# A change to a kernel

A Trainium2 kernel in Tile for eight cores. Each change is traced through the code before it is run; then its result is given, and at the end why.

## The inputs

From the reference program:

~~~python
kernel_name = 'mk_xattn_ffn_d1_seqx_r4_0c28ee'
~~~

The reference program's inputs, by name, type and shape, before any split over the cores:

~~~text
x: bfloat16 [8, 256, 256]
ctx_1024: bfloat16 [8, 256, 256]
L0_xattn_Wq: bfloat16 [256, 256]
L0_xattn_bq: bfloat16 [256]
L0_xattn_Wk: bfloat16 [256, 256]
L0_xattn_bk: bfloat16 [256]
L0_xattn_Wv: bfloat16 [256, 256]
L0_xattn_bv: bfloat16 [256]
L0_xattn_Wo: bfloat16 [256, 256]
L0_xattn_bo: bfloat16 [256]
L0_ffn_Wr: bfloat16 [8, 256]
L0_ffn_W1: bfloat16 [8, 1024, 256]
L0_ffn_b1: bfloat16 [8, 1024]
L0_ffn_W2: bfloat16 [8, 256, 1024]
L0_ffn_b2: bfloat16 [8, 256]
~~~

## The kernel

This version passes the check below.

~~~python
from concourse import mybir
from concourse.masks import make_identity
BF = mybir.dt.bfloat16
F32 = mybir.dt.float32
I32 = mybir.dt.int32
U32 = mybir.dt.uint32
A = mybir.AluOpType
AF = mybir.ActivationFunctionType
AX = mybir.AxisListType
E = mybir.EngineType
SAFE2 = 16.0 * 60.0 * 60.0
ALL = ("core_a", "core_b", "hbm")
def input_shard_spec():
    return {"x": (ALL, None, None), "ctx_1024": (ALL, None, None)}
def kernel(tc, ins, outs):
    nc = tc.nc
    out = outs[0]
    x = ins["x"][0]
    ctx = ins["ctx_1024"][0]
    Wq, Wk, Wv, Wo = (ins[f"L0_xattn_W{c}"][:, :] for c in "qkvo")
    bq, bv, bo = (ins[f"L0_xattn_b{c}"] for c in "qvo")
    Wr = ins["L0_ffn_Wr"][:, :]
    W1, b1 = ins["L0_ffn_W1"], ins["L0_ffn_b1"]
    W2, b2 = ins["L0_ffn_W2"], ins["L0_ffn_b2"]
    V, S, G, T = nc.vector, nc.scalar, nc.gpsimd, nc.tensor
    with (
        tc.sbuf_pool(name="const", bufs=1) as cp,
        tc.sbuf_pool(name="work", bufs=2) as wp,
        tc.psum_pool(name="ps", bufs=1) as pp,
        tc.manual_schedule(engines={E.PE, E.Activation, E.DVE, E.Pool}),
    ):
        BUFS = {"t": 4, "m": 1, "o": 1, "h": 1, "y": 1}
        def ps(tag, shape, dt, name):
            return pp.tile(shape, dt, name=name, tag=tag, bufs=BUFS[tag])
        ctxT = cp.tile([128, 2, 256], BF, name="ctxT")
        WvT = cp.tile([128, 2, 256], BF, name="WvT")
        WoT = cp.tile([128, 2, 256], BF, name="WoT")
        W1T = [cp.tile([128, 2, 1024], BF, name=f"W1T{e}") for e in range(8)]
        W2T = [cp.tile([128, 8, 256], BF, name=f"W2T{e}") for e in range(8)]
        xin = [cp.tile([128, 256], BF, name=f"xin{t}") for t in range(2)]
        Wqn = cp.tile([128, 2, 256], BF, name="Wqn")
        Wkn = cp.tile([128, 2, 256], BF, name="Wkn")
        Wrn = cp.tile([8, 256], BF, name="Wrn")
        b1n = cp.tile([64, 128], BF, name="b1n")
        b2n = cp.tile([8, 256], BF, name="b2n")
        bvB = cp.tile([128, 256], BF, name="bvB")
        boB = cp.tile([128, 256], BF, name="boB")
        bpad = cp.tile([1, 16, 32], BF, name="bpad")
        bcol = cp.tile([128, 4], F32, name="bcol")
        ident = cp.tile([128, 128], BF, name="ident")
        r2 = "(t p) c -> p t c"
        S.dma_start(xin[0][:], x[0:128, :])
        S.dma_start(Wkn[:], Wk.rearrange(r2, p=128))
        S.dma_start(Wqn[:], Wq.rearrange(r2, p=128))
        S.dma_start(bvB[:], bv[:].partition_broadcast(128))
        S.dma_start(boB[:], bo[:].partition_broadcast(128))
        nc.sync.dma_start_transpose(ctxT[:], ctx)
        nc.sync.dma_start_transpose(WvT[:], Wv)
        nc.sync.dma_start_transpose(WoT[:], Wo)
        for e in range(8):
            nc.sync.dma_start_transpose(W1T[e][:], W1[e])
            nc.sync.dma_start_transpose(W2T[e][:], W2[e])
        wz = cp.tile([128, 512], BF, name="wz")
        V.memset(wz[:], 0.0)
        make_identity(nc, ident[:])
        V.memset(bpad[:, :, 16:32], 0.0)
        G.dma_start(bpad[:, :, 0:16], bq[:].rearrange("(o h d) -> o h d", o=1, d=16))
        iota_i = cp.tile([128, 8], I32, name="iota_i")
        G.iota(iota_i[:], pattern=[[1, 8]], base=0, channel_multiplier=0)
        G.dma_start(xin[1][:], x[128:256, :])
        G.dma_start(Wrn[:], Wr)
        G.dma_start(b1n[:], b1[:, :].rearrange("e (t m) -> (e t) m", m=128))
        mhalf = cp.tile([128, 1], F32, name="mhalf")
        V.memset(mhalf[:], -0.5)
        ones = cp.tile([1, 256], BF, name="ones")
        V.memset(ones[:], 1.0)
        WkP = cp.tile([128, 2, 16, 32], BF, name="WkP")
        V.memset(WkP[:, :, :, 16:32], 0.0)
        WqP = cp.tile([128, 2, 16, 32], BF, name="WqP")
        V.memset(WqP[:, :, :, 16:32], 0.0)
        Vaug = cp.tile([128, 2, 16, 17], BF, name="Vaug")
        V.memset(Vaug[:, :, :, 16:17], 1.0)
        colones = cp.tile([128, 1], BF, name="colones")
        V.memset(colones[:], 1.0)
        blk = cp.tile([128, 4], BF, name="blk")
        V.memset(blk[:], 0.0)
        for j in range(4):
            V.memset(blk[32 * j : 32 * j + 32, j : j + 1], 1.0)
        identF = cp.tile([128, 128], F32, name="identF")
        V.tensor_copy(identF[:], ident[:])
        krow = cp.tile([128, 1], F32, name="krow")
        V.tensor_reduce(krow[:], identF[:].rearrange("p (a b) -> p a b", b=32)[:, :, 16], axis=AX.X, op=A.add)
        iota8 = cp.tile([128, 8], F32, name="iota8")
        V.tensor_copy(iota8[:], iota_i[:])
        dz = wp.tile([128, 1], F32, name="dz")
        S.copy(dz[:], mhalf[:])
        wu = ps("h", [128, 512], F32, "wu")
        def warm_pe(n):
            for _ in range(n):
                T.matmul(wu[:], wz[:, 0:128], wz[:], start=True, stop=True)
        warm_pe(7)
        bps = ps("m", [128, 4], F32, "bps")
        for g in range(4):
            T.matmul(bps[:, g : g + 1], bpad[:, 4 * g : 4 * g + 4, :].rearrange("o a b -> o (a b)"), ones[:, 0:1], start=True, stop=True)
        def pad_tr(nat, c, tag):
            p = ps(tag, [128, 2, 128], BF, "pw")
            for o in range(2):
                T.transpose(p[:, o, :], nat[:, o, c * 128 : c * 128 + 128], ident[:])
            return p
        def pad_copy(p, dst, c, eng):
            v = p[:].rearrange("p o (h d) -> p (o h) d", d=16)
            (eng.copy if eng is S else eng.tensor_copy)(dst[:, c, :, 0:16], v)
        def wslice(w, c, g):
            return w[:, c, 4 * g : 4 * g + 4, :].rearrange("p a b -> p (a b)")
        def q_mm(o, t, g):
            for c in range(2):
                T.matmul(o, wslice(WqP, c, g), xnT[t][:, c, :], start=(c == 0), stop=(c == 1))
        def ln_tiles(nm):
            return [wp.tile([128, n], F32, name=f"{p}{nm}") for p, n in (("st", 6), ("mv", 2), ("ve", 1), ("rs", 1))]
        def ln_finish(st, mv, ve, rs):
            V.tensor_scalar(ve[:], mv[:, 1:2], 1e-5, None, op0=A.add)
            G.tensor_tensor(rs[:], ve[:], mhalf[:], op=A.pow)
            return mv, rs
        def ln_stats(src, nm):
            st, mv, ve, rs = ln_tiles(nm)
            V.bn_stats(st[:], src[:])
            V.bn_aggr(mv[:], st[:])
            return ln_finish(st, mv, ve, rs)
        def ln_apply(dst, src, mv, rs):
            V.tensor_scalar(dst[:], src[:], mv[:, 0:1], rs[:, 0:1], op0=A.subtract, op1=A.mult)
        KT = cp.tile([128, 4, 256], BF, name="KT")
        xnT = [cp.tile([128, 2, 128], BF, name=f"xnT{t}") for t in range(2)]
        QT = cp.tile([128, 4, 2, 128], BF, name="QT")
        xn = [cp.tile([128, 256], BF, name=f"xn{t}") for t in range(2)]
        KS = cp.tile([128, 4, 256], BF, name="KS")
        QS = [cp.tile([128, 4, 128], BF, name=f"QS{t}") for t in range(2)]
        def k_mm(gp):
            kp = ps("to"[gp], [128, 2, 256], F32, "kp")
            for i in range(2):
                for c in range(2):
                    T.matmul(kp[:, i, :], wslice(WkP, c, 2 * gp + i), ctxT[:, c, :], start=(c == 0), stop=(c == 1))
            return kp
        def x_tr(t):
            xp = ps("t", [128, 2, 128], BF, "xp")
            for c in range(2):
                T.transpose(xp[:, c, :], xn[t][:, c * 128 : c * 128 + 128], ident[:])
            return xp
        a0 = ln_stats(xin[0], "a0")
        l1 = ln_tiles("a1")
        V.bn_stats(l1[0][:], xin[1][:])
        pk = [pad_tr(Wkn, c, "t") for c in range(2)]
        pq = [pad_tr(Wqn, c, "ty"[c]) for c in range(2)]
        pad_copy(pk[0], WkP, 0, V)
        pad_copy(pk[1], WkP, 1, S)
        V.bn_aggr(l1[1][:], l1[0][:])
        V.tensor_copy(bcol[:], bps[:])
        ln_apply(xn[0], xin[0], *a0)
        a1 = ln_finish(*l1)
        pad_copy(pq[0], WqP, 0, V)
        pad_copy(pq[1], WqP, 1, V)
        xp0 = x_tr(0)
        V.tensor_copy(xnT[0][:], xp0[:])
        k0 = k_mm(0)
        S.activation(KT[:, 0:2, :], k0[:], AF.Identity, bias=krow[:, 0:1])
        def q_half(t, gp, tags="ym"):
            qp = ps(tags[gp], [128, 2, 128], F32, f"qp{gp}")
            for i in range(2):
                q_mm(qp[:, i, :], t, 2 * gp + i)
            V.tensor_tensor(
                QT[:, 2 * gp : 2 * gp + 2, t, :], qp[:], bcol[:, 2 * gp : 2 * gp + 2].unsqueeze(2).to_broadcast([128, 2, 128]), op=A.add
            )
        q_half(0, 0)
        G.tensor_tensor(KS[:, 0:2, :], KT[:, 0:2, :], KT[:, 0:2, :], op=A.mult)
        k1 = k_mm(1)
        q_half(0, 1)
        G.tensor_tensor(QS[0][:], QT[:, :, 0, :], QT[:, :, 0, :], op=A.mult)
        V.tensor_scalar(KT[:, 2:4, :], k1[:], krow[:, 0:1], None, op0=A.add)
        ln_apply(xn[1], xin[1], *a1)
        G.tensor_tensor(KS[:, 2:4, :], KT[:, 2:4, :], KT[:, 2:4, :], op=A.mult)
        PT = cp.tile([128, 16, 2, 2, 128], BF, name="PT")
        Ops = [None, None]
        def sts(t, *ns):
            for n in ns:
                g0, j = 2 * (n // 4), n % 4
                tp = ps("t", [128, 2, 2, 128], F32, "tp")
                r = slice(32 * j, 32 * j + 32)
                for i in range(2):
                    for k in range(2):
                        T.matmul(tp[:, i, k, :], KT[r, g0 + i, k * 128 : k * 128 + 128], QT[r, g0 + i, t, :], start=True, stop=True)
                h0 = 8 * (n // 4) + j
                S.activation(PT[:, h0 : h0 + 5 : 4, :, t, :], tp[:], AF.Exp, scale=0.25)
        def pv(t, *ns, o=None):
            for n in ns:
                h0 = 8 * (n // 4) + n % 4
                for h in (h0, h0 + 4):
                    for k in range(2):
                        T.matmul((o or Ops[t])[:, h, 0:17], PT[:, h, k, t, :], Vaug[:, k, h, :], start=(k == 0), stop=(k == 1))
        def true_max_softmax():
            negI = wp.tile([128, 128], BF, name="negI")
            V.tensor_scalar(negI[:], ident[:], -1.0, None, op0=A.mult)
            stg = wp.tile([128, 2, 4, 128], BF, name="stg")
            V.memset(stg[:], 0.0)
            KD = cp.tile([128, 4, 4, 256], BF, name="KD")
            V.memset(KD[:], 0.0)
            for j in range(4):
                V.tensor_copy(KD[32 * j : 32 * j + 32, :, j, :], KT[32 * j : 32 * j + 32, :, :])
            for t in range(2):
                for g in range(4):
                    for j in (0, 2):
                        sp = ps("t", [128, 2, 256], F32, "sp")
                        T.matmul(sp[:].rearrange("p a b -> p (a b)"), QT[:, g, t, :], KD[:, g, j : j + 2, :].rearrange("p a b -> p (a b)"), start=True, stop=True)
                        V.tensor_reduce(stg[:, t, g, 32 * j + 16 : 32 * j + 49 : 32], sp[:], axis=AX.X, op=A.max)
            qm = wp.tile([128, 4, 2, 128], BF, name="qm")
            for gp in range(2):
                mT = ps("y", [128, 2, 2, 128], F32, "mT")
                for i in range(2):
                    for t in range(2):
                        T.matmul(mT[:, i, t, :], stg[:, t, 2 * gp + i, :], negI[:], start=True, stop=True)
                V.tensor_tensor(qm[:, 2 * gp : 2 * gp + 2, :, :], mT[:], QT[:, 2 * gp : 2 * gp + 2, :, :], op=A.add)
            for h in range(16):
                g, r = h // 4, slice(32 * (h % 4), 32 * (h % 4) + 32)
                tp = ps("t", [128, 2, 256], F32, "tpm")
                for k in range(2):
                    T.matmul(
                        tp[:, k, :], KT[r, g, k * 128 : k * 128 + 128], qm[r, g, :, :].rearrange("p a b -> p (a b)"), start=True, stop=True
                    )
                S.activation(PT[:, h, :, :, :].rearrange("p k t q -> p k (t q)"), tp[:], AF.Exp, scale=0.25)
        WrT = cp.tile([128, 2, 8], BF, name="WrT")
        b1T = cp.tile([128, 64], F32, name="b1T")
        sts(0, 0, 1)
        sts(0, 2, 3)
        vps = [ps("my"[k], [128, 256], F32, "vp") for k in range(2)]
        for k in range(2):
            for c in range(2):
                T.matmul(vps[k][:], ctxT[:, c, k * 128 : k * 128 + 128], WvT[:, c, :], start=(c == 0), stop=(c == 1))
        xp1 = ps("o", [128, 2, 128], BF, "xp1")
        for c in range(2):
            T.transpose(xp1[:, c, :], xn[1][:, c * 128 : c * 128 + 128], ident[:])
        V.tensor_copy(xnT[1][:], xp1[:])
        for k in range(2):
            V.tensor_tensor(
                Vaug[:, k, :, 0:16], vps[k][:].rearrange("p (h d) -> p h d", d=16), bvB[:].rearrange("p (h d) -> p h d", d=16), op=A.add
            )
        xb = [cp.tile([128, 256], F32, name=f"xb{t}") for t in range(2)]
        for t in range(2):
            G.tensor_tensor(xb[t][:], xin[t][:], boB[:], op=A.add)
        sts(0, 4, 5)
        q_half(1, 0, "my")
        q_half(1, 1, "my")
        Ops[0] = ps("o", [128, 16, 32], F32, "Ops0")
        pv(0, 0, 1)
        sts(0, 6, 7)
        wrp = ps("y", [128, 80], BF, "wrp")
        for c in range(2):
            T.transpose(wrp[:, 8 * c : 8 * c + 8], Wrn[:, c * 128 : c * 128 + 128], ident[0:8, 0:8])
        T.transpose(wrp[:, 16:80], b1n[:], ident[0:64, 0:64])
        V.tensor_copy(WrT[:].rearrange("p a b -> p (a b)"), wrp[:, 0:16])
        V.tensor_copy(b1T[:], wrp[:, 16:80])
        V.tensor_tensor(QS[1][:], QT[:, :, 1, :], QT[:, :, 1, :], op=A.mult)
        warm_pe(1)
        pv(0, 2, 3)
        sts(1, 0, 1)
        nrm = ps("m", [128, 4, 4, 4], F32, "nrm")
        for i, (src, w) in enumerate(((KS, 0), (KS, 1), (QS[0], 0), (QS[1], 0))):
            for g in range(4):
                T.matmul(nrm[:, i, g, :], src[:, g, w * 128 : w * 128 + 128], blk[:], start=True, stop=True)
        nm = wp.tile([128, 2], BF, name="nm")
        V.tensor_reduce(nm[:], nrm[:].rearrange("p (a b) g j -> p a (b g j)", a=2), axis=AX.X, op=A.max)
        pv(0, 4, 5)
        sts(1, 2, 3)
        warm_pe(1)
        pv(0, 6, 7)
        G.dma_start(b2n[:], b2[:, :])
        x1 = [cp.tile([128, 256], F32, name=f"x1{t}") for t in range(2)]
        x2 = [cp.tile([128, 256], F32, name=f"x2{t}") for t in range(2)]
        x2T = [cp.tile([128, 2, 128], BF, name=f"x2T{t}") for t in range(2)]
        x2L = [cp.tile([128, 2, 128], BF, name=f"x2L{t}") for t in range(2)]
        wgt = [cp.tile([128, 8], F32, name=f"wgt{t}") for t in range(2)]
        acc = [cp.tile([128, 256], F32, name=f"acc{t}") for t in range(2)]
        OT = [cp.tile([128, 2, 128], BF, name=f"OT{t}") for t in range(2)]
        On = [cp.tile([128, 256], BF, name=f"On{t}") for t in range(2)]
        lb = [ln_tiles(f"b{t}") for t in range(2)]
        def tail_norm(t, o):
            rec = wp.tile([128, 16], F32, name="rec")
            V.reciprocal(rec[:], o[:, :, 16])
            V.tensor_tensor(
                On[t][:].rearrange("p (h d) -> p h d", d=16),
                o[:, :, 0:16],
                rec[:].unsqueeze(2).to_broadcast([128, 16, 16]),
                op=A.mult,
            )
        def tail_tr(t):
            op_ = ps("m", [128, 2, 128], BF, "op_")
            for c in range(2):
                T.transpose(op_[:, c, :], On[t][:, c * 128 : c * 128 + 128], ident[:])
            V.tensor_copy(OT[t][:], op_[:])
        def tail_wo(t):
            xo = ps("m", [128, 256], F32, "xo")
            for c in range(2):
                T.matmul(xo[:], OT[t][:, c, :], WoT[:, c, :], start=(c == 0), stop=(c == 1))
            V.tensor_tensor(x1[t][:], xo[:], xb[t][:], op=A.add)
            st, mv, ve, rs = lb[t]
            V.bn_stats(st[:], x1[t][:])
            V.bn_aggr(mv[:], st[:])
            ln_finish(st, mv, ve, rs)
        box = {}
        def tail_x2(t):
            xp = ps("m", [128, 2, 128], F32, "xp2")
            for c in range(2):
                T.transpose(xp[:, c, :], x2[t][:, c * 128 : c * 128 + 128], identF[:])
            V.tensor_copy(x2T[t][:], xp[:])
            box["xp", t] = xp
        def tail_lo(t):
            V.tensor_tensor(x2L[t][:], box["xp", t][:], x2T[t][:], op=A.subtract)
        def route_a(t):
            lg = ps("m", [128, 8], F32, "lg")
            for i, src in enumerate((x2T[t], x2L[t])):
                for c in range(2):
                    T.matmul(lg[:], src[:, c, :], WrT[:, c, :], start=(i + c == 0), stop=(i + c == 2))
            sc = wp.tile([128, 8], F32, name="sc")
            m8 = wp.tile([128, 8], F32, name="m8")
            i8 = wp.tile([128, 8], U32, name="i8")
            V.tensor_copy(sc[:], lg[:])
            V.max(m8[:], sc[:])
            V.max_index(i8[:], m8[:], sc[:])
            d = wp.tile([128, 1], F32, name="d")
            V.tensor_tensor(d[:], m8[:, 1:2], m8[:, 0:1], op=A.subtract)
            fi = wp.tile([128, 2], F32, name="fi")
            V.tensor_copy(fi[:], i8[:, 0:2])
            return d, fi
        def route_b(t, d, fi):
            th = wp.tile([128, 1], F32, name="th")
            S.activation(th[:], d[:], AF.Tanh, scale=0.5)
            w12 = wp.tile([128, 2], F32, name="w12")
            V.tensor_scalar(w12[:, 0:1], th[:], -0.5, 0.5, op0=A.mult, op1=A.add)
            V.tensor_scalar(w12[:, 1:2], th[:], 0.5, 0.5, op0=A.mult, op1=A.add)
            oh = wp.tile([128, 2, 8], F32, name="oh")
            for k in range(2):
                V.tensor_scalar(oh[:, k, :], iota8[:], fi[:, k : k + 1], w12[:, k : k + 1], op0=A.is_equal, op1=A.mult)
            V.tensor_tensor(wgt[t][:], oh[:, 0, :], oh[:, 1, :], op=A.add)
            wgb = wp.tile([128, 8], BF, name=f"wgb{t}")
            V.tensor_copy(wgb[:], wgt[t][:])
            return wgb
        def route_c(t, wgb):
            wTp = ps("m", [8, 128], BF, "wTp")
            T.transpose(wTp[:], wgb[:], ident[:])
            wT = wp.tile([8, 128], BF, name="wT")
            V.tensor_copy(wT[:], wTp[:])
            return wT
        def route_d(t, wT):
            b2p = ps("m", [128, 256], F32, "b2p")
            T.matmul(b2p[:], wT[:], b2n[:], start=True, stop=True)
            V.tensor_tensor(acc[t][:], b2p[:], x1[t][:], op=A.add)
        nt = ps("y", [1, 2, 128], F32, "nt")
        for i in range(2):
            T.matmul(nt[:, i, :], nm[:, i : i + 1], ident[:], start=True, stop=True)
        n2 = wp.tile([1, 2], F32, name="n2")
        V.tensor_reduce(n2[:], nt[:], axis=AX.X, op=A.max)
        bnd = wp.tile([1, 1], F32, name="bnd")
        G.tensor_tensor(bnd[:], n2[:, 0:1], n2[:, 1:2], op=A.mult)
        flag = wp.tile([1, 1], I32, name="flag")
        G.tensor_scalar(flag[:], bnd[:], SAFE2, None, op0=A.is_gt)
        tail_norm(0, Ops[0])
        sts(1, 4, 5)
        warm_pe(1)
        tail_tr(0)
        sts(1, 6, 7)
        tail_wo(0)
        ln_apply(x2[0], x1[0], lb[0][1], lb[0][3])
        unsafe = nc.values_load(
            flag[0:1, 0:1], engines=[E.PE, E.DVE, E.Activation, E.Pool], skip_runtime_bounds_check_because="a comparison writes 0 or 1"
        )
        with tc.If(unsafe != 0, preferred_fallthrough_block=True):
            true_max_softmax()
            o0 = ps("m", [128, 16, 32], F32, "Ofb")
            pv(0, *range(8), o=o0)
            tail_norm(0, o0)
            tail_tr(0)
            tail_wo(0)
            ln_apply(x2[0], x1[0], lb[0][1], lb[0][3])
        Ops[1] = ps("o", [128, 16, 32], F32, "Ops1")
        pv(1, 0, 1, 2, 3)
        tail_x2(0)
        pv(1, 4, 5, 6, 7)
        tail_norm(1, Ops[1])
        tail_lo(0)
        fin = [cp.tile([128, 256], BF, name=f"fin{t}") for t in range(2)]
        warm = wp.tile([128, 1], F32, name="warm")
        S.activation(warm[:], mhalf[:], AF.Gelu)
        def w1_half(t, e, hT, half):
            ph = ps("t", [128, 4, 128], F32, "ph")
            for i in range(4):
                m = 4 * half + i
                for c in range(2):
                    T.matmul(ph[:, i, :], W1T[e][:, c, m * 128 : m * 128 + 128], x2T[t][:, c, :], start=(c == 0), stop=(c == 1))
            if half == 0:
                for i in range(4):
                    S.activation(hT[:, i, :], ph[:, i, :], AF.Gelu, bias=b1T[:, e * 8 + i : e * 8 + i + 1])
            else:
                hb = wp.tile([128, 4, 128], F32, name="hb")
                V.tensor_tensor(hb[:], ph[:], b1T[:, e * 8 + 4 : e * 8 + 8].unsqueeze(2).to_broadcast([128, 4, 128]), op=A.add)
                S.activation(hT[:, 4:8, :], hb[:], AF.Gelu)
        def w2_mm(t, e, hT):
            py = ps("y", [128, 256], F32, "py")
            for m in range(8):
                T.matmul(py[:], hT[:, m, :], W2T[e][:, m, :], start=(m == 0), stop=(m == 7))
            return py
        def w2_acc(t, e, py, last):
            dst = fin if last else acc
            V.scalar_tensor_tensor(dst[t][:], py[:], wgt[t][:, e : e + 1], acc[t][:], op0=A.mult, op1=A.add)
        def f0():
            box["r0"] = route_a(0)
        def f1():
            box["wgb0"] = route_b(0, *box["r0"])
        def f2():
            tail_tr(1)
        def f3():
            box["wT0"] = route_c(0, box["wgb0"])
        def f4():
            tail_wo(1)
        def f5():
            route_d(0, box["wT0"])
        def f6():
            ln_apply(x2[1], x1[1], lb[1][1], lb[1][3])
        def f7():
            tail_x2(1)
            tail_lo(1)
        def f8():
            box["r1"] = route_a(1)
        def f9():
            box["wgb1"] = route_b(1, *box["r1"])
        def f10():
            box["wT1"] = route_c(1, box["wgb1"])
        def f11():
            route_d(1, box["wT1"])
        side = {
            (0, 0): [f0],
            (0, 1): [f2, f1],
            (0, 2): [],
            (1, 0): [f3, f4],
            (1, 1): [f5],
            (1, 2): [],
            (2, 0): [f6],
            (2, 1): [f7],
            (3, 0): [f8],
            (3, 1): [f9],
            (4, 0): [f10],
            (4, 1): [f11],
        }
        order = [(0, 0), (0, 1), (0, 2), (0, 3), (1, 0), (1, 1), (1, 2), (1, 3), (0, 4), (0, 5), (1, 4), (0, 6), (0, 7), (1, 5), (1, 6), (1, 7)]
        hTs = []
        def run_w2(u):
            t, e = order[u]
            w2_acc(t, e, w2_mm(t, e, hTs[u]), e == 7)
        for u, (t, e) in enumerate(order):
            hTs.append(wp.tile([128, 8, 128], BF, name="hT", bufs=4))
            for half in range(2):
                w1_half(t, e, hTs[u], half)
                for f in side.get((u, half), ()):
                    f()
            if 1 <= u < 14:
                run_w2(u - 1)
        run_w2(13)
        run_w2(14)
        run_w2(15)
        every = [cp.tile([128, 8, 256], BF, name=f"every{t}") for t in range(2)]
        ov = out[:, :, :].rearrange("r (t p) h -> t p r h", p=128)
        for t in range(2):
            G.tensor_copy(every[t][:, 0, 0:8], fin[0][:, 0:8])
        with tc.collective(replica_groups=[list(range(8))], shared_outs=[every[0][:], every[1][:]], sems=2) as cc:
            for t in range(2):
                cc.remote_dma_broadcast_einops(every[t][:], fin[t][:], remote_sem=cc.sems[t], repeat="R p f -> S p R f")
                cc.wait_inc(cc.sems[t], 16, acquire=[every[t][:]])
                nc.sync.dma_start(ov[t], every[t][:])
~~~

## The check

Each version is built for the chip and then run in the instruction-level simulator with its race detector on. The run must end, and the outputs must be finite and agree with the reference within bounds. A version can fail by a data race, a semaphore race, a deadlock, NaN or inf, wrong values, a read of memory that it has not written, or a refusal by the build. The simulator fills memory that was never written with NaN and refuses most reads of bytes that still belong to an earlier tile. Tile gives a tile its slot at its first write; tiles of one tag take their slots in the order in which the code first writes them, while other ready work may be reordered; a deadlock over slots is found when the kernel is built.

## Change 1, to the kernel above

~~~diff
--- before.py
+++ after.py
@@ -44,7 +44,7 @@
         b1n = cp.tile([64, 128], BF, name="b1n")
         b2n = cp.tile([8, 256], BF, name="b2n")
         bvB = cp.tile([128, 256], BF, name="bvB")
-        boB = cp.tile([128, 256], BF, name="boB")
+        bo1 = cp.tile([1, 256], BF, name="bo1")
         bpad = cp.tile([1, 16, 32], BF, name="bpad")
         bcol = cp.tile([128, 4], F32, name="bcol")
         ident = cp.tile([128, 128], BF, name="ident")
@@ -52,15 +52,13 @@
         S.dma_start(xin[0][:], x[0:128, :])
         S.dma_start(Wkn[:], Wk.rearrange(r2, p=128))
         S.dma_start(Wqn[:], Wq.rearrange(r2, p=128))
-        S.dma_start(bvB[:], bv[:].partition_broadcast(128))
-        S.dma_start(boB[:], bo[:].partition_broadcast(128))
         nc.sync.dma_start_transpose(ctxT[:], ctx)
         nc.sync.dma_start_transpose(WvT[:], Wv)
         nc.sync.dma_start_transpose(WoT[:], Wo)
         for e in range(8):
             nc.sync.dma_start_transpose(W1T[e][:], W1[e])
             nc.sync.dma_start_transpose(W2T[e][:], W2[e])
-        wz = cp.tile([128, 512], BF, name="wz")
+        wz = cp.tile([128, 256], BF, name="wz")
         V.memset(wz[:], 0.0)
         make_identity(nc, ident[:])
         V.memset(bpad[:, :, 16:32], 0.0)
@@ -94,11 +92,13 @@
         V.tensor_copy(iota8[:], iota_i[:])
         dz = wp.tile([128, 1], F32, name="dz")
         S.copy(dz[:], mhalf[:])
+        S.dma_start(bvB[:], bv[:].partition_broadcast(128))
+        S.dma_start(bo1[:], bo[:].unsqueeze(0))
         wu = ps("h", [128, 512], F32, "wu")
         def warm_pe(n):
             for _ in range(n):
-                T.matmul(wu[:], wz[:, 0:128], wz[:], start=True, stop=True)
-        warm_pe(7)
+                T.matmul(wu[:, 0:256], wz[:, 0:128], wz[:], start=True, stop=True)
+        warm_pe(14)
         bps = ps("m", [128, 4], F32, "bps")
         for g in range(4):
             T.matmul(bps[:, g : g + 1], bpad[:, 4 * g : 4 * g + 4, :].rearrange("o a b -> o (a b)"), ones[:, 0:1], start=True, stop=True)
@@ -116,16 +116,16 @@
             for c in range(2):
                 T.matmul(o, wslice(WqP, c, g), xnT[t][:, c, :], start=(c == 0), stop=(c == 1))
         def ln_tiles(nm):
-            return [wp.tile([128, n], F32, name=f"{p}{nm}") for p, n in (("st", 6), ("mv", 2), ("ve", 1), ("rs", 1))]
-        def ln_finish(st, mv, ve, rs):
-            V.tensor_scalar(ve[:], mv[:, 1:2], 1e-5, None, op0=A.add)
-            G.tensor_tensor(rs[:], ve[:], mhalf[:], op=A.pow)
+            return [wp.tile([128, n], F32, name=f"{p}{nm}") for p, n in (("st", 6), ("mv", 2), ("rs", 1))]
+        def ln_finish(st, mv, rs):
+            V.tensor_scalar(mv[:, 1:2], mv[:, 1:2], 1e-5, None, op0=A.add)
+            G.tensor_tensor(rs[:], mv[:, 1:2], mhalf[:], op=A.pow)
             return mv, rs
         def ln_stats(src, nm):
-            st, mv, ve, rs = ln_tiles(nm)
+            st, mv, rs = ln_tiles(nm)
             V.bn_stats(st[:], src[:])
             V.bn_aggr(mv[:], st[:])
-            return ln_finish(st, mv, ve, rs)
+            return ln_finish(st, mv, rs)
         def ln_apply(dst, src, mv, rs):
             V.tensor_scalar(dst[:], src[:], mv[:, 0:1], rs[:, 0:1], op0=A.subtract, op1=A.mult)
         KT = cp.tile([128, 4, 256], BF, name="KT")
@@ -233,6 +233,10 @@
         for k in range(2):
             for c in range(2):
                 T.matmul(vps[k][:], ctxT[:, c, k * 128 : k * 128 + 128], WvT[:, c, :], start=(c == 0), stop=(c == 1))
+        for c in range(2):
+            T.matmul(wu[:, 256 + 8 * c : 264 + 8 * c], Wrn[:, c * 128 : c * 128 + 128], ident[0:8, 0:8], start=True, stop=True)
+        T.matmul(wu[:, 272:336], b1n[:], ident[0:64, 0:64], start=True, stop=True)
+        warm_pe(2)
         xp1 = ps("o", [128, 2, 128], BF, "xp1")
         for c in range(2):
             T.transpose(xp1[:, c, :], xn[1][:, c * 128 : c * 128 + 128], ident[:])
@@ -241,35 +245,26 @@
             V.tensor_tensor(
                 Vaug[:, k, :, 0:16], vps[k][:].rearrange("p (h d) -> p h d", d=16), bvB[:].rearrange("p (h d) -> p h d", d=16), op=A.add
             )
-        xb = [cp.tile([128, 256], F32, name=f"xb{t}") for t in range(2)]
-        for t in range(2):
-            G.tensor_tensor(xb[t][:], xin[t][:], boB[:], op=A.add)
         sts(0, 4, 5)
+        warm_pe(2)
+        sts(0, 6, 7)
         q_half(1, 0, "my")
         q_half(1, 1, "my")
+        V.tensor_tensor(QS[1][:], QT[:, :, 1, :], QT[:, :, 1, :], op=A.mult)
         Ops[0] = ps("o", [128, 16, 32], F32, "Ops0")
-        pv(0, 0, 1)
-        sts(0, 6, 7)
-        wrp = ps("y", [128, 80], BF, "wrp")
-        for c in range(2):
-            T.transpose(wrp[:, 8 * c : 8 * c + 8], Wrn[:, c * 128 : c * 128 + 128], ident[0:8, 0:8])
-        T.transpose(wrp[:, 16:80], b1n[:], ident[0:64, 0:64])
-        V.tensor_copy(WrT[:].rearrange("p a b -> p (a b)"), wrp[:, 0:16])
-        V.tensor_copy(b1T[:], wrp[:, 16:80])
-        V.tensor_tensor(QS[1][:], QT[:, :, 1, :], QT[:, :, 1, :], op=A.mult)
+        pv(0, 0, 1, 2, 3)
+        sts(1, 0, 1)
         warm_pe(1)
-        pv(0, 2, 3)
-        sts(1, 0, 1)
+        pv(0, 4, 5)
+        sts(1, 2, 3)
+        pv(0, 6, 7)
         nrm = ps("m", [128, 4, 4, 4], F32, "nrm")
         for i, (src, w) in enumerate(((KS, 0), (KS, 1), (QS[0], 0), (QS[1], 0))):
             for g in range(4):
                 T.matmul(nrm[:, i, g, :], src[:, g, w * 128 : w * 128 + 128], blk[:], start=True, stop=True)
         nm = wp.tile([128, 2], BF, name="nm")
-        V.tensor_reduce(nm[:], nrm[:].rearrange("p (a b) g j -> p a (b g j)", a=2), axis=AX.X, op=A.max)
-        pv(0, 4, 5)
-        sts(1, 2, 3)
-        warm_pe(1)
-        pv(0, 6, 7)
+        V.tensor_copy(WrT[:].rearrange("p a b -> p (a b)"), wu[:, 256:272])
+        V.tensor_copy(b1T[:], wu[:, 272:336])
         G.dma_start(b2n[:], b2[:, :])
         x1 = [cp.tile([128, 256], F32, name=f"x1{t}") for t in range(2)]
         x2 = [cp.tile([128, 256], F32, name=f"x2{t}") for t in range(2)]
@@ -290,22 +285,25 @@
                 op=A.mult,
             )
         def tail_tr(t):
-            op_ = ps("m", [128, 2, 128], BF, "op_")
+            op_ = ps("yo"[t], [128, 2, 128], BF, "op_")
             for c in range(2):
                 T.transpose(op_[:, c, :], On[t][:, c * 128 : c * 128 + 128], ident[:])
             V.tensor_copy(OT[t][:], op_[:])
-        def tail_wo(t):
-            xo = ps("m", [128, 256], F32, "xo")
-            for c in range(2):
-                T.matmul(xo[:], OT[t][:, c, :], WoT[:, c, :], start=(c == 0), stop=(c == 1))
-            V.tensor_tensor(x1[t][:], xo[:], xb[t][:], op=A.add)
-            st, mv, ve, rs = lb[t]
-            V.bn_stats(st[:], x1[t][:])
+        def tail_res(t, xo):
+            T.matmul(xo[:], ident[:], xin[t][:], start=True, stop=False)
+            T.matmul(xo[:], ones[:, 0:128], bo1[:], start=False, stop=False)
+        def tail_wo(t, xo):
+            for c in range(2):
+                T.matmul(xo[:], OT[t][:, c, :], WoT[:, c, :], start=False, stop=(c == 1))
+            st, mv, rs = lb[t]
+            V.bn_stats(st[:], xo[:])
             V.bn_aggr(mv[:], st[:])
-            ln_finish(st, mv, ve, rs)
+            ln_finish(st, mv, rs)
+        def ps_xo():
+            return ps("m", [128, 256], F32, "xo")
         box = {}
         def tail_x2(t):
-            xp = ps("m", [128, 2, 128], F32, "xp2")
+            xp = ps("yo"[t], [128, 2, 128], F32, "xp2")
             for c in range(2):
                 T.transpose(xp[:, c, :], x2[t][:, c * 128 : c * 128 + 128], identF[:])
             V.tensor_copy(x2T[t][:], xp[:])
@@ -351,34 +349,38 @@
             b2p = ps("m", [128, 256], F32, "b2p")
             T.matmul(b2p[:], wT[:], b2n[:], start=True, stop=True)
             V.tensor_tensor(acc[t][:], b2p[:], x1[t][:], op=A.add)
-        nt = ps("y", [1, 2, 128], F32, "nt")
+        tail_norm(0, Ops[0])
+        V.tensor_reduce(nm[:], nrm[:].rearrange("p (a b) g j -> p a (b g j)", a=2), axis=AX.X, op=A.max)
+        sts(1, 4, 5)
+        nt = wu[0:1, 256:512].rearrange("p (a b) -> p a b", a=2)
+        tail_tr(0)
         for i in range(2):
             T.matmul(nt[:, i, :], nm[:, i : i + 1], ident[:], start=True, stop=True)
         n2 = wp.tile([1, 2], F32, name="n2")
-        V.tensor_reduce(n2[:], nt[:], axis=AX.X, op=A.max)
+        V.tensor_reduce(n2[:], nt, axis=AX.X, op=A.max)
         bnd = wp.tile([1, 1], F32, name="bnd")
         G.tensor_tensor(bnd[:], n2[:, 0:1], n2[:, 1:2], op=A.mult)
         flag = wp.tile([1, 1], I32, name="flag")
         G.tensor_scalar(flag[:], bnd[:], SAFE2, None, op0=A.is_gt)
-        tail_norm(0, Ops[0])
-        sts(1, 4, 5)
-        warm_pe(1)
-        tail_tr(0)
+        xo0 = ps_xo()
+        tail_res(0, xo0)
         sts(1, 6, 7)
-        tail_wo(0)
-        ln_apply(x2[0], x1[0], lb[0][1], lb[0][3])
+        tail_wo(0, xo0)
+        warm_pe(2)
         unsafe = nc.values_load(
             flag[0:1, 0:1], engines=[E.PE, E.DVE, E.Activation, E.Pool], skip_runtime_bounds_check_because="a comparison writes 0 or 1"
         )
         with tc.If(unsafe != 0, preferred_fallthrough_block=True):
             true_max_softmax()
-            o0 = ps("m", [128, 16, 32], F32, "Ofb")
+            o0 = ps("t", [128, 16, 32], F32, "Ofb")
             pv(0, *range(8), o=o0)
             tail_norm(0, o0)
             tail_tr(0)
-            tail_wo(0)
-            ln_apply(x2[0], x1[0], lb[0][1], lb[0][3])
+            tail_res(0, xo0)
+            tail_wo(0, xo0)
         Ops[1] = ps("o", [128, 16, 32], F32, "Ops1")
+        ln_apply(x2[0], xo0, lb[0][1], lb[0][2])
+        S.copy(x1[0][:], xo0[:])
         pv(1, 0, 1, 2, 3)
         tail_x2(0)
         pv(1, 4, 5, 6, 7)
@@ -401,7 +403,7 @@
                 V.tensor_tensor(hb[:], ph[:], b1T[:, e * 8 + 4 : e * 8 + 8].unsqueeze(2).to_broadcast([128, 4, 128]), op=A.add)
                 S.activation(hT[:, 4:8, :], hb[:], AF.Gelu)
         def w2_mm(t, e, hT):
-            py = ps("y", [128, 256], F32, "py")
+            py = ps("yh"[e % 2], [128, 256], F32, "py")
             for m in range(8):
                 T.matmul(py[:], hT[:, m, :], W2T[e][:, m, :], start=(m == 0), stop=(m == 7))
             return py
@@ -417,11 +419,14 @@
         def f3():
             box["wT0"] = route_c(0, box["wgb0"])
         def f4():
-            tail_wo(1)
+            box["xo1"] = ps_xo()
+            tail_res(1, box["xo1"])
+            tail_wo(1, box["xo1"])
         def f5():
             route_d(0, box["wT0"])
         def f6():
-            ln_apply(x2[1], x1[1], lb[1][1], lb[1][3])
+            ln_apply(x2[1], box["xo1"], lb[1][1], lb[1][2])
+            V.tensor_copy(x1[1][:], box["xo1"][:])
         def f7():
             tail_x2(1)
             tail_lo(1)
~~~

### Trace

1. Diff, hunk by hunk:
   - `boB` [128,256] becomes `bo1` [1,256]. The `bvB` load and the new `bo1` load move on the ScalarE queue to after `S.copy(dz...)`.
   - `wz` halves to 256 columns; `warm_pe` writes `wu[:, 0:256]`, 14 times at first.
   - `ln_tiles` returns three tiles (`ve` gone); `ln_finish` updates `mv[:, 1:2]` in place.
   - The Wr and b1 transposes become matmuls into `wu[:, 256:336]`, tag "h"; `wrp` and `xb` go.
   - `sts`, `pv`, `QS[1]` and `nrm` are reordered; the copies to `WrT` and `b1T` now read `wu`.
   - `op_` and `xp2` move from "m" to "y" (t=0) and "o" (t=1).
   - `tail_res` puts x and bo into `xo`; `tail_wo` accumulates onto it and takes statistics from PSUM. `xo` stays in "m".
   - `nt` becomes a view of `wu`; `Ofb` moves to "t"; `xo0` is read after the If.
   - `py` alternates between "y" and "h".
   - f4 allocates `xo1`; f6 reads it for `ln_apply` and for a copy to `x1[1]`.

2. Loads. `bo[:].unsqueeze(0)` is [1,256], matching `bo1`. `bvB` is still loaded by DMA before its first read in the `Vaug` add. `boB` has no remaining reader because the `xb` loop is removed. Closed.

3. LayerNorm tiles. Does any caller still unpack four? `ln_stats` and `tail_wo` unpack `st, mv, rs`; `ln_finish(*l1)` passes three; the uses `lb[0][2]` and `lb[1][2]` select rs. In place, `mv[:, 1:2]` receives var+eps, GpSimd raises it to -0.5 from SBUF, and `ln_apply` reads only `mv[:, 0:1]`. Tile tracks the dependency. Closed.

4. `wu` as shared bank. It is [128,512] F32, 2048 bytes, one bank. Wr fills columns 256:264 and 264:272, with lhsT [8,128] and rhs [8,8]; b1 fills 272:336, with lhsT [64,128] and rhs [64,64]. Could a later `warm_pe`, with `start=True`, destroy them? It writes columns 0:256 only. The Trainium skill's PSUM page says the first matmul of a group clears the written bits of the bank, not the data. Each of these is a single-matmul group, so nothing later accumulates on cleared bits. Closed by `wu[:, 0:256]`.

5. `nt = wu[0:1, 256:512]` overlaps the Wr and b1 results on partition 0. The copies `V.tensor_copy(WrT..., wu[:, 256:272])` and `V.tensor_copy(b1T[:], wu[:, 272:336])` are written earlier, so the `nt` matmuls are ordered behind them as write after read. The reduce reads [1,2,128], fully written for i=0 and 1. Closed.

6. Early order. `QS[1]` is formed after both `q_half(1, ...)` calls and before `nrm`. `pv(0, 0, 1, 2, 3)` needs `PT` heads from `sts(0, 0..3)`, already written, and `pv(0, 4..7)` follows `sts(0, 6, 7)`. `Vaug` is written before `Ops[0]`. Tag "o" goes k1, xp1, Ops0, each read before the next. Closed.

7. Tag "m" up to the If, with `"m": 1`: bps (copied to `bcol`), qp1, vps[0], qp0 for t=1, nrm, xo0. `nrm` is last read by the `nm` reduce, which is written before `xo0 = ps_xo()` is filled. Closed.

8. Accumulation in `xo0`. `ident` times `xin[0]` with start=True writes all 256 columns; `ones[:, 0:128]` [1,128] with `bo1` [1,256] adds bo; the two Wo matmuls add with start=False. `sts(1, 6, 7)` in between writes "t", another bank. No other start hits the "m" bank. All operands are BF and the output is fp32. Values close.

9. The If branch. `true_max_softmax` uses "t" and "y"; `o0` takes a "t" slot; `tail_tr(0)` takes "y"; `tail_res(0, xo0)` restarts the group with start=True, so the earlier sum is overwritten. No new "m" tile is wanted while `xo0` lives. After the branch `ln_apply(x2[0], xo0, ...)` and `S.copy(x1[0][:], xo0[:])` are its last reads. The next "m" tile is `lg` in f0. Closed for t=0.

10. Tags "y", "o" and "h" later. `xp2` for t=0 in "y" is last read by `tail_lo(0)`, before the first `py`. `Ops1` in "o" is read by `tail_norm(1)`, before `op_` in f2; `op_` is copied to `OT[1]`, before `xp2` of t=1 in f7. `wu` is last used by the `warm_pe(2)` before the If, so an odd-e `py` can take "h". Closed.

11. Tag "m" for the side work, by `side` and `order`:
    - u=0 half 0: f0 fills `lg`, read into `sc` at once.
    - u=0 half 1: f2 and f1 use no "m".
    - u=1 half 0: f3 fills `wTp`, copied to `wT` at once; then f4 fills `xo1` and runs `V.bn_stats(st[:], xo[:])`.
    - u=1 half 1: f5 calls `route_d(0, ...)`: `b2p = ps("m", [128, 256], F32, "b2p")`.
    - u=2 half 0: f6 reads `ln_apply(x2[1], box["xo1"], ...)` and `V.tensor_copy(x1[1][:], box["xo1"][:])`.
    Is `xo1` free when `b2p` is first written? Formerly `V.tensor_tensor(x1[t][:], xo[:], xb[t][:], op=A.add)` inside `tail_wo` was the last read of xo, so it was. Now its two last reads sit in f6, one unit after f5.

12. Can the readers run ahead? `tc.manual_schedule(engines={E.PE, E.Activation, E.DVE, E.Pool})` keeps PE and VectorE in written order. The `b2p` matmul on PE waits for the "m" slot, which is freed only after f6's VectorE reads. Those stand on VectorE behind f5's `V.tensor_tensor(acc[0][:], b2p[:], x1[0][:], op=A.add)`, which waits for the `b2p` matmul. Thus b2p matmul → release of xo1 → f6 → acc add → b2p matmul: a cycle. With `BUFS` giving "m" a single slot and `side` unchanged, no second slot exists.

13. Remaining places. For t=1, `route_a(1)`, `route_c(1)` and `route_d(1)` come after f6 and would find "m" free. The collective is untouched. The new PSUM operands go to VectorE and ScalarE; `mv` and `rs` on GpSimd are SBUF. The `bn_stats` read of `xo` is a single PSUM input. No earlier refusal appears.

14. Weighing: the arithmetic of the residual accumulation and of the packed `wu` bank holds. The lifetime of `xo1` across `b2p` is a certain slot cycle on the fixed engine order, independent of the flag and the data. The forecast is a deadlock over the single "m" slot, found when the kernel is built.

Verdict before the run: it deadlocks (chance of passing: 4 in 100).

### Result

The version deadlocked.

~~~text
concourse.bass_interp.DeadlockException: Deadlock detected!
Tile b2p_859 (needed by I-860, InstMatmult from kernel.py::350) is waiting for a slot of tag 'm' of pool 'ps' (bufs=1); all of that tag's slots are held by xo_838.
If the tiles on a line above must be live at the same time, raise bufs= for their tag or give some of them another tag.
Core 0, ins I-861, InstTensorTensor from kernel.py::351 deadlocked waiting for instruction I-860, InstMatmult from kernel.py::350 to complete in instruction I-861
Core 0, ins I-863, InstMatmult from kernel.py::408 deadlocked waiting for instruction I-860, InstMatmult from kernel.py::350 to start in instruction I-863
Core 0, ins I-864, InstMatmult from kernel.py::408 deadlocked waiting for instruction I-863, InstMatmult from kernel.py::408 to start in instruction I-864
Core 0, ins I-865, InstMatmult from kernel.py::408 deadlocked waiting for instruction I-864, InstMatmult from kernel.py::408 to start in instruction I-865
Core 0, ins I-871, InstTensorScalarPtr from kernel.py::412 deadlocked waiting for instruction I-870, InstMatmult from concourse/ke
~~~

## Trying a fix

Steps 11 and 12 found this fault: `b2p_859`, first written by I-860, needs the one "m" slot held by `xo_838`, while I-861, the `acc` add, waits on I-860 and stands before f6's reads. A repair must put f6 ahead of f5.

~~~diff
--- before.py
+++ after.py
@@ -444,7 +444,7 @@
             (0, 2): [],
             (1, 0): [f3, f4],
-            (1, 1): [f5],
+            (1, 1): [f6, f5],
             (1, 2): [],
-            (2, 0): [f6],
+            (2, 0): [],
             (2, 1): [f7],
             (3, 0): [f8],
~~~

f6 needs only `xo1` and `lb[1]`, both produced in f4, so its VectorE reads can finish and free "m" before the `b2p` matmul. f5 still precedes `run_w2(0)`, the first reader of `acc[0]`, and f7 still follows f6. No buffer is added. Later "m" tiles are read at once. The remaining risk is a fault in the late tags "y", "h" or "o", or in the values, that the deadlock hid; it looks small. Chance of passing: 90 in 100.

The patched version passed the check.

The run confirms that reading `xo1` before `b2p` is written cures the cycle, in simulation only, the patched version not having been run on a chip. "A repair must put f6 ahead of f5" is too strong: `f5` ahead of `f4` in `(1, 0)` would also separate the two lifetimes. The change stays whole. The patch gives up running `f5` before `f6`, so the `acc[0]` add now stands behind a LayerNorm that waits on GpSimd.

## Why change 1 failed

A tile in a single-slot tag keeps its slot until its last use, read or write, so no read of it may stand, on an in-order engine, behind work that needs the next tile of that tag. Here `BUFS` gives "m" one slot and `tc.manual_schedule` keeps the written order. Before the change, the add of `xb[t]` inside `tail_wo(1)` was the last read of `xo`, ahead of `route_d(0)` on VectorE, so the same order of `f5` and `f6` was safe.

On a chip. The build stops while the instructions are being ordered, so no program exists and nothing reaches a chip.

The trace in hindsight. The forecast was right, by the real cause. Step 11 decided it by listing the "m" tiles against `side`, and step 12 by closing the cycle on the fixed engine order; both hold. The failing run did not test the arithmetic of steps 4, 5 and 8. The patched version keeps the packed `wu` bank and the residual accumulation and passes the check; that result covers them together, not each hunk alone.

To carry over. When a change moves the last read of a single-slot tile later, list the tiles of that tag between its first write and its new last read. If that last read waits, through data or through the fixed order of an engine, for the first write of one of them, the build deadlocks.
